# A change to a kernel

A Trainium2 kernel in raw Bass. Each change is traced through the code before it is run; then its result is given, and at the end why.

## The inputs

From the reference program:

~~~python
kernel_name = 'mk_gnn_preln_d2_gnn_r64_6a6c5a'
~~~

The reference program's inputs, by name, type and shape:

~~~text
x: float32 [100000, 48]
src: int32 [25000]
dst: int32 [25000]
edge_attr_40: float32 [25000, 40]
edge_type_8: int32 [25000]
edge_weight: float32 [25000]
edge_weight1: float32 [25000, 1]
node_type_119: int32 [100000]
node_vec: float32 [100000]
L0_gnn_W1: float32 [48, 40]
L0_gnn_b1: float32 [48]
L0_gnn_W2: float32 [48, 48]
L0_gnn_b2: float32 [48]
L0_gnn_emb: float32 [119, 32]
L0_gnn_adaptW: float32 [32, 32]
L0_gnn_gamma: float32 [48]
L0_gnn_beta: float32 [48]
L1_gnn_weight1: float32 [8, 48, 48]
L1_gnn_weight2: float32 [8, 48, 48]
L1_gnn_bias1: float32 [48]
L1_gnn_bias2: float32 [48]
~~~

## The kernel

This version passes the check below. Parts that the changes do not touch are left out, as marked.

~~~python
from contextlib import ExitStack
import concourse.bass as bass
from concourse import mybir
import numpy as np
F32 = mybir.dt.float32
I32 = mybir.dt.int32
BF16 = mybir.dt.bfloat16
ALU = mybir.AluOpType
ACT = mybir.ActivationFunctionType
AX_X = mybir.AxisListType.X
P = 128
N = 100000
E = 25000
H = 48
RAD = 40
NREL = 8
NTYPE = 119
GEMB = 32
CUTOFF = 6.0
EPS = 1e-5
TILES = 4
BE = TILES * P
NBLOCK = -(-E // BE)
COLS = NBLOCK * TILES
NR = 16
NP = NBLOCK * P * NR
NT = NP + TILES * P
NULL = N
assert NULL < NP
TW = H + 2
AW = H + 1
XW = 2 * AW
G = TILES + NR
LO = 2 * P
NHI = NP // LO
assert NHI * LO == NP
CW1 = NREL * H
KC = CW1 // P
OFF = -1.0e30
HALF = 64
PC = NR * H
HR = NR // 2
KEPT = PC + 2 * G
AHEAD = 34
ARRIVE = 8
LAG = 18
LAG1 = 4
AHEAD1 = 6
FIRST = 4
BEHIND = 2
STEPS = 14
PRERUN = FIRST + 2 * STEPS
T2S = 3
SKEW = 4
ROUNDS = NBLOCK + SKEW
assert SKEW % 2 == 0 and SKEW > T2S
FILLS = 14
RUN = 788
assert NT * XW % (FILLS * RUN) == 0
SLOTS = 4
RES = 38
POOL_SET = 15
CONSTS = 13
def place(t):
    return sum(P * (u + 1) for u in range(t))
WIN = place(TILES)
def build(nc, table, both, xt_in_dram, xn_in_dram, types, edge_src, edge_dst, src_rows, dst_rows, edge_feat, dist, norm, rel,
          w1t, b1, w2b, embt, adaptt, gamma, beta, rw1, rb1, rw2, rb2, out):
    agg0 = nc.dram_tensor("agg0", [2 * NT, AW], F32).ap()
    agg1 = nc.dram_tensor("agg1", [NT, H], F32).ap()
    kept = nc.dram_tensor("kept", [NBLOCK, P, KEPT], F32).ap()
    x_mid = nc.dram_tensor("x_mid", [NBLOCK, P, PC], F32).ap()
    low = nc.dram_tensor("low", [NBLOCK, BE], BF16).ap()
# ... lines 74 to 79 left out
    with ExitStack() as ctx:
        def sb(name, shape, dt=F32):
            return ctx.enter_context(nc.sbuf_tensor(name, shape, dt))
        def sem(name):
            return ctx.enter_context(nc.semaphore(name))
        def ring_of(make, n, name, *args):
            return [make(f"{name}_{s}", *args) for s in range(n)]
        def pair_of(make, name, *args):
            return ring_of(make, 2, name, *args)
        ident = sb("ident", [P, P])
        iota_rel = sb("iota_rel", [P, NREL])
        upto = sb("upto", [P, BE])
        eps = sb("eps", [P, 1])
        eps_sq = sb("eps_sq", [P, 1])
        gamma_b = sb("gamma_b", [P, H])
        beta_b = sb("beta_b", [P, H])
        rb2_b = sb("rb2_b", [P, H])
# ... lines 97 to 99 left out
        dst_all = sb("dst_all", [P, COLS], I32)
# ... lines 101 to 103 left out
        rows = pair_of(sb, "rows", [P, BE], I32)
        same = pair_of(sb, "same", [P, WIN])
# ... lines 106 to 130 left out
        msg1_t = sb("msg1_t", [P, BE // 2])
        msg1 = sb("msg1", [P, TILES, H])
        ahead1 = sb("ahead1", [P, TILES])
        turned1 = sb("turned1", [P, TILES])
        once1 = ring_of(sb, LAG1, "once1", [P, TILES], I32)
        sums1 = ring_of(sb, LAG1, "sums1", [P, TILES, H])
        junk_l = t2[0][:, :, :].rearrange("p r w -> p (r w)")
        junk_q = t2[1][:, :, :].rearrange("p r w -> p (r w)")
        words = t2[2][:, :, :].rearrange("p r w -> p (r w)").bitcast(I32)
        types_in = words[:, 0:2 * NHI]
        src_in = words[0:NBLOCK, 2 * NHI:2 * NHI + BE]
        low_int = words[0:NBLOCK, 2 * NHI + BE:2 * NHI + 2 * BE]
        low_sb = kept_in[0][0:NBLOCK, 0:BE // 2].bitcast(BF16)
        with ExitStack() as stage_one:
            def sb1(name, shape, dt=F32):
                return stage_one.enter_context(nc.sbuf_tensor(name, shape, dt))
# ... lines 147 to 200 left out
        def x_rows(b):
            if b < NBLOCK - RES:
                return x2[b % 2][:, :, :]
            at = (NBLOCK - 1 - b) * NR
            return x_res[:, at:at + G, :]
# ... lines 206 to 215 left out
        def psum(name, shape):
            return ctx.enter_context(nc.psum_tensor(name, shape, F32))
# ... lines 218 to 224 left out
        yrstd = ps_flat[:, G * H + G:G * H + 2 * G]
        ps_sums1 = ps_m[:, BE // 2:BE // 2 + TILES * H]
        ps_k = pair_of(psum, "ps_k", [P, 2, 512])
        ps_c = ps_k[0]
        ps_l = [ps_k[1][:, a, 0:NHI] for a in range(2)]
        ps_h1 = ps_m[0:H, :]
        ps_gate = ps_s[:, BE // 2:BE // 2 + TILES * H]
        nodes_in = ring_of(sem, ARRIVE, "nodes_in")
        rows_in = pair_of(sem, "rows_in")
        feat_in = pair_of(sem, "feat_in")
        lows_in = pair_of(sem, "lows_in")
        xt_in = pair_of(sem, "xt_in")
        xn_in = pair_of(sem, "xn_in")
        kept_stored = pair_of(sem, "kept_stored")
# ... lines 239 to 244 left out
        names = ("idx_in consts_in types_in_done src_in_done rw1_in rb1_in wide_set agg1_set low_stored added0 added1 "
# ... lines 246 to 249 left out
                 "h1_done gate_in_done gate_done glog_done raw_done msum_done msg_done weight_done sums_done "
                 "sums_copied "
                 "asum_done ac_done asq_done arl_done avar_done arsum_done astd_done apc_done "
                 "tot_done rtot_done ktot_done u_done y_done ysq_done yssq_done yvar_done ystd_done yrstd_done ynrm_done "
                 "ygam_done x2_done x2b_done stat_done cen_done sq_done evar_done estd_done erstd_done rel_done "
                 "h2_done h2t_done h2t_copied k0_done k1_done k2_done relu0_done relu1_done relu2_done m1_done m1_copied "
                 "m1t_done msg1_done same1_done turned1_done once1_done sums1_done sums1_copied "
                 "x_beta_done out_done").split()
        S = {n: sem(n) for n in names}
        def need(eng, semaphore, value):
            if value > 0:
                eng.wait_ge(semaphore, value)
        def uses(b, slots):
            return b // slots + 1
        def rows_of(i):
            return slice(0 if i < NBLOCK else TILES, G if i >= SKEW else TILES)
        def chunk_uses(i):
            return len(range(i, SKEW - 1, -T2S))
        blk = ctx.enter_context(nc.Block())
        @blk.sync
        def _(sp):
            def bc(a, n):
                return a.rearrange("(o n) -> o n", o=1).to_broadcast([P, n])
            def load_feat(b):
                need(sp, S["h1_done"], b - 1)
                sp.dma_start(feat[b % 2][:, :], edge_feat[b]).then_inc(feat_in[b % 2], 16)
            def load_rows(b):
                need(sp, S["same_done"], b - 1)
                sp.dma_start(rows[b % 2][:, :], src_rows[b:b + 1, :].to_broadcast([P, BE])).then_inc(rows_in[b % 2], 16)
            def load_lows(b):
                need(sp, S["low_hot_done"], b - 1)
                sp.dma_start(lows[b % 2][:, :], low[b:b + 1, :].to_broadcast([P, BE])).then_inc(lows_in[b % 2], 16)
            def load_xt(c):
                need(sp, S["c_done"], c - 1)
                need(sp, S["dc_done"], c - 1)
                sp.dma_start(xt[c % 2][0:2 * H, 0:HR // 2 * P], xt_in_dram[c]).then_inc(xt_in[c % 2], 16)
                sp.dma_start(xn[c % 2][:, :], xn_in_dram[c]).then_inc(xn_in[c % 2], 16)
            sp.dma_start(dst_all[:, :], edge_dst).then_inc(S["idx_in"], 16)
            sp.dma_start(src_in[:, :], src_rows).then_inc(S["src_in_done"], 16)
            sp.dma_start(src_all[:, :], edge_src).then_inc(S["idx_in"], 16)
# ... lines 290 to 325 left out
            for b in range(NBLOCK):
# ... lines 327 to 338 left out
                sp.dma_start(kept[b], kept_out[b % 2][:, :]).then_inc(kept_stored[b % 2], 16)
            sp.wait_ge(kept_stored[0], 16 * uses(NBLOCK - 1, 2))
            sp.wait_ge(kept_stored[1], 16 * uses(NBLOCK - 2, 2))
            sp.wait_ge(S["added0"], 16 * COLS)
            def load_wide(i):
                s = i % T2S
                if i - T2S >= SKEW:
                    sp.wait_ge(S["x2_done"], i - T2S + 1)
                sp.dma_start(t2[s][:, TILES:G, :].rearrange("p r w -> p (r w)"), wide_chunks[i - SKEW]).then_inc(chunk_in[s], 16)
            def load_kept(i):
                s = i % T2S
                sp.wait_ge(S["x2_done"], i - T2S + 1)
                sp.dma_start(kept_in[s][:, TILES * H:TILES * H + KEPT], kept[i - SKEW]).then_inc(kept_got[s], 16)
            def load_rows1(b):
                need(sp, S["same1_done"], b - 1)
                sp.dma_start(rows[b % 2][:, :], dst_rows[b:b + 1, :].to_broadcast([P, BE])).then_inc(rows_in[b % 2], 16)
            load_rows1(0)
            load_rows1(1)
            for i in range(SKEW, SKEW + T2S):
                load_wide(i)
            for i in range(ROUNDS):
                if 2 <= i < NBLOCK:
                    load_rows1(i)
                sp.wait_ge(S["x2_done"], i + 1)
                c, j = i - SKEW, i + T2S
                if 0 <= c < NBLOCK - RES:
                    sp.dma_start(x_mid[c], x2[c % 2][:, TILES:G, :].rearrange("p r w -> p (r w)")).then_inc(x_stored[c % 2], 16)
                if SKEW <= j < ROUNDS:
                    load_kept(j)
# ... lines 368 to 371 left out
            def load_mid(b):
                if b < NBLOCK - RES:
                    sp.dma_start(x_last[b % SLOTS][:, :], x_mid[b]).then_inc(last_in[b % SLOTS], 16)
# ... lines 375 to 386 left out
        def _(pool):
            def room(b):
                need(pool, S["hdst_done"], b - AHEAD + 1)
                need(pool, S["weight_done"], b - AHEAD + 1)
            def gather(b):
                room(b)
                for t in range(TILES):
                    gather_tile(b, t)
            def gather_tile(b, t):
                s = b % AHEAD
                c = b * TILES + t
                if t == 0:
                    need(pool, nodes_in[b % ARRIVE], 16 * TILES * (b // ARRIVE))
                pool.indirect_dma_start(nodes[s][:, t, :], None, table,
                                        bass.IndirectOffsetOnAxis(ap=dst_all[:, c:c + 1], axis=0)).then_inc(nodes_in[b % ARRIVE], 16)
            nc.gpsimd.memset(ident[:, :], 0.0).then_inc(S["pool_set"], 1)
            nc.gpsimd.memset(upto[:, :], 1.0).then_inc(S["pool_set"], 1)
            nc.gpsimd.memset(centre[:, :], -1.0 / H).then_inc(S["pool_set"], 1)
            nc.gpsimd.iota(iota_lo[:, :], pattern=[[P, 2]], base=0, channel_multiplier=1,
                           allow_small_or_imprecise_dtypes=True).then_inc(S["pool_set"], 1)
            pool.wait_ge(S["idx_in"], 32)
            gather(0)
            nc.gpsimd.iota(iota_hi[:, :], pattern=[[1, NHI]], base=0, channel_multiplier=0,
                           allow_small_or_imprecise_dtypes=True).then_inc(S["pool_set"], 1)
            nc.gpsimd.iota(iota_type[:, :], pattern=[[1, NTYPE]], base=0, channel_multiplier=0,
                           allow_small_or_imprecise_dtypes=True).then_inc(S["pool_set"], 1)
            nc.gpsimd.iota(iota_rel[:, :], pattern=[[1, NREL]], base=0, channel_multiplier=0,
                           allow_small_or_imprecise_dtypes=True).then_inc(S["pool_set"], 1)
            nc.gpsimd.iota(turn0_all[:, :], pattern=[[0, NBLOCK], [2 * P, TILES]], base=2 * NP + 1, channel_multiplier=2,
                           allow_small_or_imprecise_dtypes=True).then_inc(S["pool_set"], 1)
            nc.gpsimd.iota(turn1_all[:, :], pattern=[[0, NBLOCK], [P, TILES]], base=NP, channel_multiplier=1,
                           allow_small_or_imprecise_dtypes=True).then_inc(S["pool_set"], 1)
            nc.gpsimd.memset(gate_in[0][:, :], 1.0).then_inc(S["pool_set"], 1)
            nc.gpsimd.memset(gate_in[1][:, :], 1.0).then_inc(S["pool_set"], 1)
            nc.gpsimd.memset(half_pi[:, :], float(np.pi / 2)).then_inc(S["pool_set"], 1)
            nc.gpsimd.memset(eps[:, :], EPS).then_inc(S["pool_set"], 1)
            nc.gpsimd.memset(eps_sq[:, :], EPS * EPS).then_inc(S["pool_set"], 1)
            nc.gpsimd.memset(rw1_sb[:, :], OFF).then_inc(S["pool_set"], 1)
            pool.wait_ge(S["pool_set"], POOL_SET)
            nc.gpsimd.affine_select(out=ident[:, :], in_=ident[:, :], compare_op=ALU.not_equal, fill=1.0, base=0,
                                    pattern=[[-1, P]], channel_multiplier=1).then_inc(S["pool_set"], 1)
            nc.gpsimd.affine_select(out=upto[:, BE - P:BE], in_=upto[:, BE - P:BE], compare_op=ALU.is_ge, fill=0.0,
                                    base=0, pattern=[[-1, P]], channel_multiplier=1).then_inc(S["pool_set"], 1)
            nc.gpsimd.affine_select(out=centre[:, 0:H], in_=centre[:, 0:H], compare_op=ALU.is_ge, fill=0.0, base=H - 1,
                                    pattern=[[0, H]], channel_multiplier=-1).then_inc(S["pool_set"], 1)
            nc.gpsimd.affine_select(out=centre[:, H:2 * H], in_=centre[:, H:2 * H], compare_op=ALU.is_ge, fill=0.0, base=-H,
                                    pattern=[[0, H]], channel_multiplier=1).then_inc(S["pool_set"], 1)
            nc.gpsimd.memset(rw2_sb[:, :, :], 0.0).then_inc(S["pool_set"], 1)
            nc.gpsimd.memset(h2[:, :, :], 0.0).then_inc(S["pool_set"], 1)
            def add0(b, t):
                c = b * TILES + t
                if t == 0:
                    need(pool, S["added0"], 16 * c)
                pool.indirect_dma_start(agg0, bass.IndirectOffsetOnAxis(ap=once[b % LAG][:, t:t + 1], axis=0),
                                        sums[b % LAG][:, t, :], None, compute_op=ALU.add).then_inc(S["added0"], 16)
            for b in range(1, FIRST):
                gather(b)
# ... lines 444 to 460 left out
            def gather_wide(b, t):
                c = b * TILES + t
                if t == 0:
                    need(pool, S["x2_done"], b - T2S + 1)
                pool.indirect_dma_start(t2[b % T2S][:, t, :], None, wide,
                                        bass.IndirectOffsetOnAxis(ap=src_all[:, c:c + 1], axis=0)).then_inc(ends_in[b % T2S], 16)
            def add1(b, t):
                c = b * TILES + t
                if t == 0:
                    pool.wait_ge(S["once1_done"], b + 1)
                    pool.wait_ge(S["sums1_copied"], b + 1)
                    need(pool, S["added1"], 16 * c)
                pool.indirect_dma_start(agg1, bass.IndirectOffsetOnAxis(ap=once1[b % LAG1][:, t:t + 1], axis=0),
                                        sums1[b % LAG1][:, t, :], None, compute_op=ALU.add).then_inc(S["added1"], 16)
# ... lines 475 to 486 left out
        def _(pe):
# ... lines 488 to 494 left out
            def centred(c):
                need(pe, xt_in[c % 2], 16 * uses(c, 2))
                need(pe, S["rl_done"], c)
                need(pe, S["sqd_done"], c)
                for q in range(HR // 2):
                    last = mm(ps_c[:, 0, q * 2 * H:(q + 1) * 2 * H], xt[c % 2][0:2 * H, q * P:(q + 1) * P], centre[:, :],
                              start=True, stop=True)
                last.then_inc(S["c_done"], 1)
            def lookup(b, t):
                if t == 0:
                    pe.wait_ge(S["low_hot_done"], b + 1)
                need(pe, S["zsel_done"], b * TILES + t - 1)
                mm(ps_l[t % 2], low_hot[:, 0, t * P:(t + 1) * P], types_lo[:, 0, :], start=True, stop=False)
                mm(ps_l[t % 2], low_hot[:, 1, t * P:(t + 1) * P], types_lo[:, 1, :], start=False,
                   stop=True).then_inc(S["low_done"], 1)
            def h1(b):
                pe.wait_ge(feat_in[b % 2], 16 * uses(b, 2))
                need(pe, S["gate_in_done"], b)
                mm(ps_h1, w1t_sb[:, :], feat[b % 2][:, :], start=True, stop=True).then_inc(S["h1_done"], 1)
            def sums_within(ps, width, kept_same, m):
                for t in range(TILES):
                    for v in range(t, TILES):
                        at = place(v) + t * P
                        last = mm(ps[:, t * width:(t + 1) * width], kept_same[:, at:at + P], m[:, v, :],
                                  start=(v == t), stop=(v == TILES - 1))
                return last
            def sums0(b):
                pe.wait_ge(S["msg_done"], b + 1)
                pe.wait_ge(S["weight_done"], b + 1)
                pe.wait_ge(S["same_done"], b + 1)
                need(pe, S["sums_copied"], b)
                pe.wait_ge(S["glog_done"], b + 1)
                sums_within(ps_s, AW, same[b % 2], msg[b % 2]).then_inc(S["sums_done"], 1)
# ... lines 528 to 556 left out
                if b + 1 < NBLOCK:
                    h1(b + 1)
                    centred(b + 1)
            sums0(NBLOCK - 1)
            pe.wait_ge(S["rw1_in"], 3 * 16)
            pe.wait_ge(S["rb1_in"], 2 * 16 * NREL)
            for b in range(2, NBLOCK + 3):
                e, f = b - 2, b - 3
                if e < NBLOCK:
                    need(pe, S["msg1_done"], f)
                    pe.wait_ge(S["rel_done"], e + 1)
                    pe.wait_ge(S["h2_done"], e + 1)
                    need(pe, S["h2t_copied"], e)
# ... lines 570 to 573 left out
                if f >= 0:
                    pe.wait_ge(S["m1_copied"], f + 1)
                    need(pe, S["msg1_done"], f)
                    for t in range(TILES // 2):
                        last = nc.tensor.transpose(ps_t[:, BE // 2 + t * P:BE // 2 + (t + 1) * P], msg1_t[:, t * P:(t + 1) * P], ident[:, :])
                    last.then_inc(S["m1t_done"], 1)
                if e < NBLOCK:
                    pe.wait_ge(S["h2t_copied"], e + 1)
                    for k in range(KC):
                        if k == 0:
                            need(pe, S["relu2_done"], e)
                        if k == 1:
                            need(pe, S["relu1_done"], e)
                        if k == 2:
                            pe.wait_ge(S["relu0_done"], e + 1)
                        for h in range(2):
                            last = mm(ps_k[k % 2][:, h, 0:BE // 2], rw1_sb[HALF * h:HALF * h + H + NREL, k * P:(k + 1) * P],
                                      h2_t[HALF * h:HALF * h + H + NREL, :], start=True, stop=True)
                        last.then_inc(S[f"k{k}_done"], 1)
                if f >= 0:
                    pe.wait_ge(S["same1_done"], f + 1)
                    pe.wait_ge(S["msg1_done"], f + 1)
                    need(pe, S["sums1_copied"], f)
                    pe.wait_ge(S["m1_copied"], f + 1)
                    sums_within(ps_sums1, H, same[f % 2], msg1).then_inc(S["sums1_done"], 1)
                if e < NBLOCK:
                    need(pe, S["m1_copied"], e)
                    for k in range(KC):
                        pe.wait_ge(S[f"relu{k}_done"], e + 1)
                        for h in range(2):
                            last = mm(ps_m[HALF * h:HALF * (h + 1), 0:BE // 2], rw2_sb[:, k, :], hid1[:, k, h, :],
                                      start=(k == 0), stop=(k == KC - 1))
                    last.then_inc(S["m1_done"], 1)
        @blk.scalar
        def _(act):
            A = nc.scalar.activation
            act.wait_ge(S["pool_set"], POOL_SET)
            act.wait_ge(S["vec_set"], 5)
            A(cw_b[:, :], cw_a[:, :], ACT.Sin, bias=half_pi[:, :], scale=-float(np.pi) / CUTOFF).then_inc(S["act_set"], 1)
            act.wait_ge(S["consts_in"], 16 * CONSTS)
            def hidden(c):
                s = c % 2
                act.wait_ge(S["c_done"], c + 1)
                need(act, S["pc_done"], c - 1)
                need(act, S["var_d_done"], c - 1)
                A(sqd[s][:, 0:HR, :].rearrange("p r f -> p (r f)"), ps_c[:, 0, 0:HR * H], ACT.Square)
                A(rl[s][:, 0:HR, :].rearrange("p r f -> p (r f)"), ps_c[:, 0, 0:HR * H], ACT.Relu)
                act.wait_ge(S["dc_done"], c + 1)
                A(sqd[s][:, HR:NR, :], dc[:, :, :], ACT.Square).then_inc(S["sqd_done"], 1)
                A(rl[s][:, HR:NR, :], dc[:, :, :], ACT.Relu).then_inc(S["rl_done"], 1)
            def gate_hidden(b):
                act.wait_ge(S["h1_done"], b + 1)
                need(act, S["gate_done"], b - 1)
                A(gate_in[b % 2][0:H, :], ps_h1, ACT.Silu, bias=b1_sb[0:H, :], scale=1.0).then_inc(S["gate_in_done"], 1)
            def sums0_copy(b):
                act.wait_ge(S["sums_done"], b + 1)
                need(act, S["added0"], 16 * TILES * (b - LAG + 1))
                nc.scalar.copy(sums[b % LAG][:, :, :].rearrange("p t w -> p (t w)"), ps_s[:, 0:TILES * AW]).then_inc(S["sums_copied"], 1)
            gate_hidden(0)
            hidden(0)
            for b in range(NBLOCK):
                act.wait_ge(nodes_in[b % ARRIVE], 16 * TILES * uses(b, ARRIVE))
                need(act, S["sums_done"], b - 1)
                nc.scalar.copy(msg[b % 2][:, :, H:AW], nodes[b % AHEAD][:, :, H:H + 1]).then_inc(S["weight_done"], 1)
# ... lines 638 to 647 left out
                need(act, kept_stored[b % 2], 16 * (b // 2))
                A(kept_out[b % 2][:, PC:PC + G], kept_out[b % 2][:, PC + G:KEPT], ACT.Sqrt, bias=eps[:, :], scale=1.0 / H).then_inc(S["std_done"], 1)
                if b + 1 < NBLOCK:
                    gate_hidden(b + 1)
                    hidden(b + 1)
            sums0_copy(NBLOCK - 1)
            for b in range(-1, ROUNDS):
                a, e, f = b + 1, b - 1, b - 2
                g = b - 3
                r = rows_of(b)
                if 0 <= f < NBLOCK:
                    need(act, S["m1t_done"], g + 1)
                    act.wait_ge(S["h2t_done"], f + 1)
                    need(act, S["k2_done"], f)
                    nc.scalar.copy(h2_t[:, :], ps_t[:, 0:BE // 2]).then_inc(S["h2t_copied"], 1)
                if 0 <= g < NBLOCK:
                    act.wait_ge(S["m1t_done"], g + 1)
                    need(act, S["sums1_done"], g)
                    for t in range(TILES):
                        c = g * TILES + t
                        last = A(msg1[:, t, :], ps_t[:, BE // 2 + t * HALF:BE // 2 + t * HALF + H], ACT.Copy, scale=norm_all[:, c:c + 1])
                    last.then_inc(S["msg1_done"], 1)
                if a < NBLOCK:
                    act.wait_ge(S["ac_done"], a + 1)
                    need(act, S["avar_done"], a)
                    A(asq[:, :, :], ac[:, :, :], ACT.Square).then_inc(S["asq_done"], 1)
                    need(act, S["apc_done"], a)
                    A(arl[:, :, :], ac[:, :, :], ACT.Relu).then_inc(S["arl_done"], 1)
                if 0 <= f < NBLOCK:
                    act.wait_ge(S["k0_done"], f + 1)
                    need(act, S["m1_done"], f)
                    A(hid1[:, 0, :, :], ps_k[0][:, :, 0:BE // 2], ACT.Relu).then_inc(S["relu0_done"], 1)
                if 0 <= e < NBLOCK:
                    act.wait_ge(S["cen_done"], e + 1)
                    need(act, S["evar_done"], e)
                    A(sq[:, :, :], cen[:, :, :], ACT.Square).then_inc(S["sq_done"], 1)
                if 0 <= f < NBLOCK:
                    act.wait_ge(S["k1_done"], f + 1)
                    A(hid1[:, 1, :, :], ps_k[1][:, :, 0:BE // 2], ACT.Relu).then_inc(S["relu1_done"], 1)
                    act.wait_ge(S["k2_done"], f + 1)
                    A(hid1[:, 2, :, :], ps_k[0][:, :, 0:BE // 2], ACT.Relu).then_inc(S["relu2_done"], 1)
                if 0 <= b:
                    act.wait_ge(S["y_done"], b + 1)
                    need(act, S["yssq_done"], b)
                    A(ysq[:, r, :], y[:, r, :], ACT.Square).then_inc(S["ysq_done"], 1)
                if a < NBLOCK:
                    act.wait_ge(S["avar_done"], a + 1)
                    need(act, kept_got[a % T2S], 16 * chunk_uses(a))
                    var_at = TILES * H + PC + G
                    A(kept_in[a % T2S][:, var_at - G:var_at - G + TILES], kept_in[a % T2S][:, var_at:var_at + TILES], ACT.Sqrt, bias=eps[:, :],
                      scale=1.0 / H).then_inc(S["astd_done"], 1)
                if 0 <= e < NBLOCK:
                    act.wait_ge(S["evar_done"], e + 1)
                    need(act, S["erstd_done"], e)
                    A(estd[:, :], evar[:, :], ACT.Sqrt, bias=eps[:, :], scale=1.0 / H).then_inc(S["estd_done"], 1)
                if 0 <= b:
                    act.wait_ge(S["yvar_done"], b + 1)
                    need(act, S["yrstd_done"], b)
                    A(ystd[:, r], yvar[:, r], ACT.Sqrt, bias=eps_sq[:, :], scale=1.0 / H).then_inc(S["ystd_done"], 1)
                if 0 <= e < NBLOCK:
                    act.wait_ge(S["erstd_done"], e + 1)
                    need(act, S["h2t_done"], e)
                    for t in range(TILES):
                        last = A(h2[:, t, 0:H], cen[:, t, :], ACT.Relu, scale=erstd[:, t:t + 1])
                    last.then_inc(S["h2_done"], 1)
                if 0 <= f < NBLOCK:
                    act.wait_ge(S["m1_done"], f + 1)
                if 0 <= g < NBLOCK:
                    act.wait_ge(S["sums1_done"], g + 1)
                    need(act, S["added1"], 16 * TILES * (g - LAG1 + 1))
                    nc.scalar.copy(sums1[g % LAG1][:, :, :].rearrange("p t w -> p (t w)"), ps_sums1).then_inc(S["sums1_copied"], 1)
                if 0 <= f < NBLOCK:
                    need(act, S["m1t_done"], f)
                    nc.scalar.copy(msg1_t[:, :], ps_m[:, 0:BE // 2]).then_inc(S["m1_copied"], 1)
            for b in range(NBLOCK):
                s = b % SLOTS
                act.wait_ge(S["out_done"], b + 1)
                act.dma_start(out_chunks[b], out_sb[s][:, :]).then_inc(out_stored[s], 16)
        @blk.vector
        def _(dve):
            V = nc.vector
            def cols(a, n):
                return a.unsqueeze(2).to_broadcast([P, a.shape[1], n])
            def each(a, n):
                return a.unsqueeze(1).to_broadcast([P, n, a.shape[1]])
            dve.wait_ge(S["src_in_done"], 16)
            V.tensor_scalar(low_int[:, :], src_in[:, :], LO - 1, None, ALU.bitwise_and).then_inc(S["low_set"], 1)
            dve.wait_ge(S["low_set"], 1)
            V.tensor_copy(low_sb[:, :], low_int[:, :]).then_inc(S["low_set"], 1)
            dve.wait_ge(S["types_in_done"], 16)
            V.tensor_copy(types_lo[:, :, :].rearrange("p k n -> p (k n)"), types_in[:, :])
            dve.wait_ge(S["idx_in"], 32)
            V.tensor_scalar(hi_int[:, :], src_all[:, :], 8, None, ALU.logical_shift_right).then_inc(S["keys_set"], 1)
            V.tensor_scalar(key_all[:, :], src_all[:, :], 2.0, 1.0, ALU.mult, ALU.add).then_inc(S["keys_set"], 1)
            dve.wait_ge(S["keys_set"], 2)
            V.tensor_copy(hi_all[:, :], hi_int[:, :]).then_inc(S["keys_set"], 1)
            dve.wait_ge(S["pool_set"], POOL_SET)
            V.tensor_tensor(turn0_all[:, :], turn0_all[:, :], key_all[:, :], ALU.subtract).then_inc(S["keys_set"], 1)
            V.tensor_tensor(turn1_all[:, :], turn1_all[:, :], dst_all[:, :], ALU.subtract).then_inc(S["keys_set"], 1)
            dve.wait_ge(S["consts_in"], 16 * CONSTS)
            dve.wait_ge(S["pe_set"], 1)
            V.tensor_copy(ada[:, :], ps_t[0:GEMB, 0:NTYPE]).then_inc(S["vec_set"], 1)
            dve.wait_ge(S["pe_set"], 2)
            V.tensor_copy(q_sb[:, :], ps_q[0:NTYPE, 0:NTYPE]).then_inc(S["vec_set"], 1)
            V.tensor_copy(bias_rows[:, :, :], each(rb2_b[:, :], NR)).then_inc(S["vec_set"], 1)
            dve.wait_ge(S["pool_set"], POOL_SET + 4)
            V.tensor_tensor(centre[:, :], centre[:, :], ident[0:2 * H, 0:2 * H], ALU.add).then_inc(S["vec_set"], 1)
            V.tensor_scalar(cw_all[:, :], dist_sb[:, :], -1.0, CUTOFF, ALU.mult, ALU.min).then_inc(S["act_set"], 1)
            V.tensor_scalar(cw_b[:, :], dist_sb[:, :], CUTOFF, None, ALU.min).then_inc(S["act_set"], 1)
            dve.wait_ge(S["act_set"], 2)
            V.tensor_tensor(cw_a[:, :], cw_all[:, :], cw_b[:, :], ALU.max).then_inc(S["vec_set"], 1)
            def low_masks(b):
                dve.wait_ge(lows_in[b % 2], 16 * uses(b, 2))
                need(dve, S["low_done"], b * TILES)
                for k in range(2):
                    last = V.tensor_scalar(low_hot[:, k, :], lows[b % 2][:, :], iota_lo[:, k:k + 1], None, ALU.is_equal)
                last.then_inc(S["low_hot_done"], 1)
            def type_of(b, t):
                c = b * TILES + t
                dve.wait_ge(S["low_done"], c + 1)
                V.scalar_tensor_tensor(out=junk_l[:, t * NHI:(t + 1) * NHI], in0=iota_hi[:, :], scalar=hi_all[:, c:c + 1], in1=ps_l[t % 2],
                                       op0=ALU.is_equal, op1=ALU.mult, accum_out=zs_all[:, c:c + 1]).then_inc(S["zsel_done"], 1)
            dve.wait_ge(S["keys_set"], 5)
            low_masks(0)
            for t in range(TILES):
                type_of(0, t)
            dve.wait_ge(S["act_set"], 3)
            V.tensor_scalar(cw_a[:, :], cw_b[:, :], 1.0, 0.5, ALU.add, ALU.mult).then_inc(S["act_set"], 1)
            dve.wait_ge(S["act_set"], 4)
            V.scalar_tensor_tensor(out=cw_all[:, :], in0=dist_sb[:, :], scalar=CUTOFF, in1=cw_a[:, :],
                                   op0=ALU.is_lt, op1=ALU.mult).then_inc(S["act_set"], 1)
            dve.wait_ge(S["act_set"], 5)
            dve.wait_ge(S["pool_set"], POOL_SET + 6)
            def same_up_to(b, keys, counts, t0=0, t1=TILES):
                for t in range(t0, t1):
                    n = P * (t + 1)
                    at = place(t)
                    last = V.scalar_tensor_tensor(out=same[b % 2][:, at:at + n], in0=rows[b % 2][:, 0:n],
                                                  scalar=keys[:, b * TILES + t:b * TILES + t + 1], in1=upto[:, BE - n:BE],
                                                  op0=ALU.is_equal, op1=ALU.mult, accum_out=counts[:, t:t + 1])
                return last
            def dense_sum(c):
                dve.wait_ge(xn_in[c % 2], 16 * uses(c, 2))
                V.tensor_reduce(dsum[:, :], xn[c % 2][:, :].rearrange("p (r f) -> p r f", f=H), AX_X, ALU.add).then_inc(S["dsum_done"], 1)
            def dense_centre(c):
                dve.wait_ge(S["dsum_done"], c + 1)
                need(dve, S["rl_done"], c)
                need(dve, S["sqd_done"], c)
                V.scalar_tensor_tensor(out=dc[:, :, :], in0=cols(dsum[:, :], H), scalar=-1.0 / H,
                                       in1=xn[c % 2][:, :].rearrange("p (r f) -> p r f", f=H), op0=ALU.mult, op1=ALU.add).then_inc(S["dc_done"], 1)
            dense_sum(0)
            dense_centre(0)
            for b in range(NBLOCK):
# ... lines 801 to 842 left out
                V.scalar_tensor_tensor(out=kept_out[s][:, 0:PC].rearrange("p (r f) -> p r f", r=NR), in0=cols(rsum[:, :], H),
                                       scalar=-1.0 / H, in1=rl[s][:, :, :], op0=ALU.mult, op1=ALU.add).then_inc(S["pc_done"], 1)
                dve.wait_ge(S["std_done"], b + 1)
                V.reciprocal(rstd[:, :], kept_out[s][:, PC:PC + TILES]).then_inc(S["rstd_done"], 1)
# ... lines 847 to 855 left out
                dve.wait_ge(S["coef_done"], b + 1)
                V.tensor_tensor(coef_r[:, :], coef[:, :], rstd[:, :], ALU.mult).then_inc(S["coef_r_done"], 1)
                if b + 1 < NBLOCK:
                    type_of(b + 1, 2)
# ... lines 860 to 864 left out
                V.scalar_tensor_tensor(out=hdst[:, :, :], in0=ec[:, :, :], scalar=0.0, in1=cols(coef_r[:, :], H), op0=ALU.max,
                                       op1=ALU.mult).then_inc(S["hdst_done"], 1)
                dve.wait_ge(S["hdst_done"], b + 1)
                dve.wait_ge(S["glog_done"], b + 1)
                V.tensor_tensor(raw[:, :, :], glog[:, :, :], hdst[:, :, :], ALU.mult).then_inc(S["raw_done"], 1)
                dve.wait_ge(S["raw_done"], b + 1)
                V.tensor_reduce(msum[:, :], raw[:, :, :], AX_X, ALU.add).then_inc(S["msum_done"], 1)
                dve.wait_ge(S["msum_done"], b + 1)
                need(dve, S["sums_done"], b - 1)
                V.scalar_tensor_tensor(out=msg[s][:, :, 0:H], in0=cols(msum[:, :], H), scalar=-1.0 / H, in1=raw[:, :, :], op0=ALU.mult,
                                       op1=ALU.add).then_inc(S["msg_done"], 1)
            S2 = TILES * H
            ST, ES = S2 + PC, S2 + PC + G
            for b in range(-1, ROUNDS):
                a, e, d = b + 1, b - 1, b - 2
                yes = 0 <= b
                edges, dense = 0 <= b < NBLOCK, SKEW <= b
                r = rows_of(b)
                n = r.stop - r.start
                c = b - SKEW
                dest = x_rows(c) if dense else x2[b % 2]
# ... lines 886 to 889 left out
                if yes:
                    if dense:
                        dve.wait_ge(chunk_in[b % T2S], 16 * chunk_uses(b))
                    V.tensor_scalar(tot[:, r], on[:, r, XW - 1:XW].rearrange("p r o -> p (r o)"), 1e-8, None, ALU.max).then_inc(S["tot_done"], 1)
                if a < NBLOCK:
                    dve.wait_ge(ends_in[a % T2S], 16 * TILES * uses(a, T2S))
                    V.tensor_reduce(asum[:, :], on_a[:, 0:TILES, 0:H], AX_X, ALU.add).then_inc(S["asum_done"], 1)
                if yes:
# ... lines 898 to 902 left out
                if yes:
# ... lines 904 to 906 left out
                    if edges:
                        dve.wait_ge(S["astd_done"], b + 1)
                    V.tensor_tensor(ktot[:, r], rtot[:, r], kin[:, ST:ST + G][:, r], ALU.mult).then_inc(S["ktot_done"], 1)
                if a < NBLOCK:
                    dve.wait_ge(S["asum_done"], a + 1)
                    need(dve, S["arl_done"], a)
                    V.scalar_tensor_tensor(out=ac[:, :, :], in0=cols(asum[:, :], H), scalar=-1.0 / H, in1=on_a[:, 0:TILES, 0:H],
                                           op0=ALU.mult, op1=ALU.add).then_inc(S["ac_done"], 1)
                if yes:
                    dve.wait_ge(S["ktot_done"], b + 1)
                    need(dve, S["x2_done"], b)
                    V.tensor_tensor(v[:, r, :], on[:, r, AW:AW + H], cols(ktot[:, r], H), ALU.mult).then_inc(S["u_done"], 1)
                if 0 <= e < NBLOCK:
                    dve.wait_ge(S["stat_done"], e + 1)
# ... lines 921 to 927 left out
                if yes:
                    dve.wait_ge(S["u_done"], b + 1)
                    if edges:
                        dve.wait_ge(S["apc_done"], b + 1)
                    need(dve, S["ysq_done"], b)
                    V.tensor_tensor(y[:, r, :], v[:, r, :], kin[:, 0:S2 + PC].rearrange("p (r f) -> p r f", f=H)[:, r, :], ALU.add).then_inc(S["y_done"], 1)
                if 0 <= d < NBLOCK:
                    dve.wait_ge(rows_in[d % 2], 16 * (uses(NBLOCK - 1 - d % 2, 2) + uses(d, 2)))
                    need(dve, S["sums1_done"], d - 1)
                    same_up_to(d, dst_all, ahead1).then_inc(S["same1_done"], 1)
                if a < NBLOCK:
                    dve.wait_ge(S["asq_done"], a + 1)
                    need(dve, kept_got[a % T2S], 16 * chunk_uses(a))
                    V.tensor_reduce(kin_a[:, ES:ES + TILES], asq[:, :, :], AX_X, ALU.add).then_inc(S["avar_done"], 1)
                    dve.wait_ge(S["arl_done"], a + 1)
                    V.tensor_reduce(arsum[:, :], arl[:, :, :], AX_X, ALU.add).then_inc(S["arsum_done"], 1)
                if 0 <= e < NBLOCK:
                    dve.wait_ge(S["sq_done"], e + 1)
                    need(dve, S["estd_done"], e)
                    V.tensor_reduce(evar[:, :], sq[:, :, :], AX_X, ALU.add).then_inc(S["evar_done"], 1)
                if yes:
                    dve.wait_ge(S["ysq_done"], b + 1)
                    V.tensor_reduce(yssq[:, r], ysq[:, r, :], AX_X, ALU.add).then_inc(S["yssq_done"], 1)
                if 0 <= d < NBLOCK:
                    dve.wait_ge(S["same1_done"], d + 1)
                    V.scalar_tensor_tensor(out=turned1[:, :], in0=ahead1[:, :], scalar=1.0, in1=turn1_all[:, d * TILES:(d + 1) * TILES],
                                           op0=ALU.is_gt, op1=ALU.mult).then_inc(S["turned1_done"], 1)
                if yes:
                    dve.wait_ge(S["yssq_done"], b + 1)
                    if edges:
                        dve.wait_ge(S["avar_done"], b + 1)
                    need(dve, S["ystd_done"], b)
                    V.scalar_tensor_tensor(out=yvar[:, r], in0=kin[:, ES:ES + G][:, r], scalar=EPS, in1=yssq[:, r], op0=ALU.mult,
                                           op1=ALU.add).then_inc(S["yvar_done"], 1)
                if a < NBLOCK:
                    dve.wait_ge(S["arsum_done"], a + 1)
                    V.scalar_tensor_tensor(out=kin_a[:, 0:S2].rearrange("p (t f) -> p t f", f=H), in0=cols(arsum[:, :], H),
                                           scalar=-1.0 / H, in1=arl[:, :, :], op0=ALU.mult, op1=ALU.add).then_inc(S["apc_done"], 1)
                if 0 <= e < NBLOCK:
                    dve.wait_ge(S["estd_done"], e + 1)
                    V.reciprocal(erstd[:, :], estd[:, :]).then_inc(S["erstd_done"], 1)
                if 0 <= d < NBLOCK:
                    dve.wait_ge(S["turned1_done"], d + 1)
                    need(dve, S["added1"], 16 * TILES * (d - LAG1 + 1))
                    V.tensor_tensor(once1[d % LAG1][:, :], dst_all[:, d * TILES:(d + 1) * TILES], turned1[:, :], ALU.add).then_inc(S["once1_done"], 1)
                if yes:
                    dve.wait_ge(S["ystd_done"], b + 1)
                    V.reciprocal(yrstd[:, r], ystd[:, r]).then_inc(S["yrstd_done"], 1)
                    dve.wait_ge(S["yrstd_done"], b + 1)
                    V.tensor_tensor(v[:, r, :], y[:, r, :], cols(yrstd[:, r], H), ALU.mult).then_inc(S["ynrm_done"], 1)
                    dve.wait_ge(S["ynrm_done"], b + 1)
                    V.tensor_tensor(v[:, r, :], v[:, r, :], each(gamma_b[:, :], n), ALU.mult).then_inc(S["ygam_done"], 1)
                    dve.wait_ge(S["ygam_done"], b + 1)
                    if 0 <= c < NBLOCK - RES:
# ... lines 982 to 998 left out
def kernel(**inputs):
# ... lines 1000 to 1003 left out
    def edges(v, fill=0):
        full = np.full((ep,), fill, v.dtype)
        full[:E] = v.reshape(-1)
        return full.reshape(NBLOCK, TILES, P)
    def columns(v):
        return v.transpose(2, 0, 1).reshape(P, COLS)
# ... lines 1010 to 1018 left out
    both = np.zeros((NT, XW), np.float32)
# ... lines 1020 to 1050 left out
    for name, v in arrays.items():
        v = np.ascontiguousarray(v)
        given[f"in_{name}"] = v
        aps.append(nc.dram_tensor(f"in_{name}", v.shape, mybir.dt.from_np(v.dtype), kind="ExternalInput").ap())
    out = nc.dram_tensor("out_0", (NP, H), F32, kind="ExternalOutput").ap()
# ... lines 1056 to 1059 left out
~~~

## The check

Each version is built for the chip and then run in the instruction-level simulator with its race detector on. The run must end, and the outputs must be finite and agree with the reference within bounds. A version can fail by a data race, a semaphore race, a deadlock, NaN or inf, wrong values, a read of memory that it has not written, or a refusal by the build. The simulator fills memory that was never written with NaN and refuses most reads of bytes that still belong to an earlier tile. The race detector takes semaphore waits and drains, with what follows from them, as order. Queue order serves between TensorE's matmuls and transposes, except in the row-tile case below; on another engine it does not order a compute instruction's write after an earlier compute instruction's read, whatever the distance. It also counts as data races, when nothing orders them, two engines on one PSUM bank and 32-partition quadrant, reads included; two matmuls from different row tiles of one tiling mode into one bank and quadrant; and two Pool instructions in which different Q7 cores both read or both write the same 16 partitions, the cores being counted from each operand's start partition. A wait on an engine's compute instruction covers its earlier compute instructions. Most reads of SBUF or PSUM bytes last written under another tensor's name are refused, padding included.

## Change 1, to the kernel above

~~~diff
--- before.py
+++ after.py
@@ -59,8 +59,13 @@
 assert NT * XW % (FILLS * RUN) == 0
 SLOTS = 4
 RES = 38
-POOL_SET = 15
+POOL_SET = 16
 CONSTS = 13
+GROUP = 4
+NBITS = 32
+assert GROUP * NBITS == P
+GROUPS = -(-NBLOCK // GROUP)
+APART = -2.0 * NBITS
 def place(t):
     return sum(P * (u + 1) for u in range(t))
 WIN = place(TILES)
@@ -87,6 +92,9 @@
         def pair_of(make, name, *args):
             return ring_of(make, 2, name, *args)
         ident = sb("ident", [P, P])
+        ident_bf = sb("ident_bf", [P, P], BF16)
+        later = sb("later", [P, P], BF16)
+        bit_of = sb("bit_of", [P, 1], I32)
         iota_rel = sb("iota_rel", [P, NREL])
         upto = sb("upto", [P, BE])
         eps = sb("eps", [P, 1])
@@ -134,6 +142,7 @@
         turned1 = sb("turned1", [P, TILES])
         once1 = ring_of(sb, LAG1, "once1", [P, TILES], I32)
         sums1 = ring_of(sb, LAG1, "sums1", [P, TILES, H])
+        signs = [upto[:, :].bitcast(BF16)[:, k * BE:(k + 1) * BE] for k in range(2)]
         junk_l = t2[0][:, :, :].rearrange("p r w -> p (r w)")
         junk_q = t2[1][:, :, :].rearrange("p r w -> p (r w)")
         words = t2[2][:, :, :].rearrange("p r w -> p (r w)").bitcast(I32)
@@ -228,7 +237,9 @@
         ps_c = ps_k[0]
         ps_l = [ps_k[1][:, a, 0:NHI] for a in range(2)]
         ps_h1 = ps_m[0:H, :]
+        ps_dots = [ps_k[1][:, 0, 0:P], ps_k[1][:, 0, P:3 * P], ps_k[1][:, 1, 0:3 * P], ps_k[1][:, 0, 0:BE]]
         ps_gate = ps_s[:, BE // 2:BE // 2 + TILES * H]
+        keys_in = pair_of(sem, "keys_in")
         nodes_in = ring_of(sem, ARRIVE, "nodes_in")
         rows_in = pair_of(sem, "rows_in")
         feat_in = pair_of(sem, "feat_in")
@@ -253,7 +264,7 @@
                  "tot_done rtot_done ktot_done u_done y_done ysq_done yssq_done yvar_done ystd_done yrstd_done ynrm_done "
                  "ygam_done x2_done x2b_done stat_done cen_done sq_done evar_done estd_done erstd_done rel_done "
                  "h2_done h2t_done h2t_copied k0_done k1_done k2_done relu0_done relu1_done relu2_done m1_done m1_copied "
-                 "m1t_done msg1_done same1_done turned1_done once1_done sums1_done sums1_copied "
+                 "m1t_done msg1_done bits_done signs_done dots_done same1_done turned1_done once1_done sums1_done sums1_copied "
                  "x_beta_done out_done").split()
         S = {n: sem(n) for n in names}
         def need(eng, semaphore, value):
@@ -349,16 +360,19 @@
                 s = i % T2S
                 sp.wait_ge(S["x2_done"], i - T2S + 1)
                 sp.dma_start(kept_in[s][:, TILES * H:TILES * H + KEPT], kept[i - SKEW]).then_inc(kept_got[s], 16)
-            def load_rows1(b):
-                need(sp, S["same1_done"], b - 1)
-                sp.dma_start(rows[b % 2][:, :], dst_rows[b:b + 1, :].to_broadcast([P, BE])).then_inc(rows_in[b % 2], 16)
-            load_rows1(0)
-            load_rows1(1)
+            def load_keys(k):
+                need(sp, S["signs_done"], k - 1)
+                for q in range(GROUP):
+                    b = min(k * GROUP + q, NBLOCK - 1)
+                    sp.dma_start(rows[k % 2][q * NBITS:(q + 1) * NBITS, :],
+                                 dst_rows[b:b + 1, :].to_broadcast([NBITS, BE])).then_inc(keys_in[k % 2], 16)
+            load_keys(0)
+            load_keys(1)
             for i in range(SKEW, SKEW + T2S):
                 load_wide(i)
             for i in range(ROUNDS):
-                if 2 <= i < NBLOCK:
-                    load_rows1(i)
+                if i % GROUP == 2 and 2 <= i // GROUP + 2 < GROUPS:
+                    load_keys(i // GROUP + 2)
                 sp.wait_ge(S["x2_done"], i + 1)
                 c, j = i - SKEW, i + T2S
                 if 0 <= c < NBLOCK - RES:
@@ -404,6 +418,7 @@
             nc.gpsimd.memset(centre[:, :], -1.0 / H).then_inc(S["pool_set"], 1)
             nc.gpsimd.iota(iota_lo[:, :], pattern=[[P, 2]], base=0, channel_multiplier=1,
                            allow_small_or_imprecise_dtypes=True).then_inc(S["pool_set"], 1)
+            nc.gpsimd.iota(bit_of[:, :], pattern=[[0, 1]], base=0, channel_multiplier=1).then_inc(S["pool_set"], 1)
             pool.wait_ge(S["idx_in"], 32)
             gather(0)
             nc.gpsimd.iota(iota_hi[:, :], pattern=[[1, NHI]], base=0, channel_multiplier=0,
@@ -560,6 +575,11 @@
             sums0(NBLOCK - 1)
             pe.wait_ge(S["rw1_in"], 3 * 16)
             pe.wait_ge(S["rb1_in"], 2 * 16 * NREL)
+            def key_dots(b, t):
+                at = slice(b % GROUP * NBITS, (b % GROUP + 1) * NBITS)
+                bits = signs[b // GROUP % 2]
+                mm(ps_dots[t], bits[at, t * P:(t + 1) * P], bits[at, 0:(t + 1) * P], start=True, stop=False)
+                mm(ps_dots[t][:, t * P:(t + 1) * P], ident_bf[:, :], later[:, :], start=False, stop=True).then_inc(S["dots_done"], 1)
             for b in range(2, NBLOCK + 3):
                 e, f = b - 2, b - 3
                 if e < NBLOCK:
@@ -583,7 +603,7 @@
                         if k == 0:
                             need(pe, S["relu2_done"], e)
                         if k == 1:
-                            need(pe, S["relu1_done"], e)
+                            need(pe, S["same1_done"], TILES * e)
                         if k == 2:
                             pe.wait_ge(S["relu0_done"], e + 1)
                         for h in range(2):
@@ -591,12 +611,16 @@
                                       h2_t[HALF * h:HALF * h + H + NREL, :], start=True, stop=True)
                         last.then_inc(S[f"k{k}_done"], 1)
                 if f >= 0:
-                    pe.wait_ge(S["same1_done"], f + 1)
+                    pe.wait_ge(S["same1_done"], TILES * (f + 1))
                     pe.wait_ge(S["msg1_done"], f + 1)
                     need(pe, S["sums1_copied"], f)
                     pe.wait_ge(S["m1_copied"], f + 1)
                     sums_within(ps_sums1, H, same[f % 2], msg1).then_inc(S["sums1_done"], 1)
                 if e < NBLOCK:
+                    pe.wait_ge(S["signs_done"], e // GROUP + 1)
+                    pe.wait_ge(S["relu1_done"], e + 1)
+                    for t in range(TILES - 1):
+                        key_dots(e, t)
                     need(pe, S["m1_copied"], e)
                     for k in range(KC):
                         pe.wait_ge(S[f"relu{k}_done"], e + 1)
@@ -604,6 +628,8 @@
                             last = mm(ps_m[HALF * h:HALF * (h + 1), 0:BE // 2], rw2_sb[:, k, :], hid1[:, k, h, :],
                                       start=(k == 0), stop=(k == KC - 1))
                     last.then_inc(S["m1_done"], 1)
+                    pe.wait_ge(S["same1_done"], TILES * e + 2)
+                    key_dots(e, TILES - 1)
         @blk.scalar
         def _(act):
             A = nc.scalar.activation
@@ -651,6 +677,14 @@
                     gate_hidden(b + 1)
                     hidden(b + 1)
             sums0_copy(NBLOCK - 1)
+            def same1_copy(b, t):
+                act.wait_ge(S["dots_done"], b * TILES + t + 1)
+                if t == 0:
+                    need(act, S["sums1_done"], b - 1)
+                    need(act, S["turned1_done"], b)
+                n = P * (t + 1)
+                A(same[b % 2][:, place(t):place(t) + n], ps_dots[t], ACT.Relu, bias=1.0 - NBITS,
+                  accum_out=ahead1[:, t:t + 1]).then_inc(S["same1_done"], 1)
             for b in range(-1, ROUNDS):
                 a, e, f = b + 1, b - 1, b - 2
                 g = b - 3
@@ -690,6 +724,9 @@
                     act.wait_ge(S["y_done"], b + 1)
                     need(act, S["yssq_done"], b)
                     A(ysq[:, r, :], y[:, r, :], ACT.Square).then_inc(S["ysq_done"], 1)
+                if 0 <= f < NBLOCK:
+                    same1_copy(f, 0)
+                    same1_copy(f, 1)
                 if a < NBLOCK:
                     act.wait_ge(S["avar_done"], a + 1)
                     need(act, kept_got[a % T2S], 16 * chunk_uses(a))
@@ -711,6 +748,7 @@
                         last = A(h2[:, t, 0:H], cen[:, t, :], ACT.Relu, scale=erstd[:, t:t + 1])
                     last.then_inc(S["h2_done"], 1)
                 if 0 <= f < NBLOCK:
+                    same1_copy(f, 2)
                     act.wait_ge(S["m1_done"], f + 1)
                 if 0 <= g < NBLOCK:
                     act.wait_ge(S["sums1_done"], g + 1)
@@ -719,6 +757,7 @@
                 if 0 <= f < NBLOCK:
                     need(act, S["m1t_done"], f)
                     nc.scalar.copy(msg1_t[:, :], ps_m[:, 0:BE // 2]).then_inc(S["m1_copied"], 1)
+                    same1_copy(f, 3)
             for b in range(NBLOCK):
                 s = b % SLOTS
                 act.wait_ge(S["out_done"], b + 1)
@@ -751,6 +790,9 @@
             V.tensor_copy(q_sb[:, :], ps_q[0:NTYPE, 0:NTYPE]).then_inc(S["vec_set"], 1)
             V.tensor_copy(bias_rows[:, :, :], each(rb2_b[:, :], NR)).then_inc(S["vec_set"], 1)
             dve.wait_ge(S["pool_set"], POOL_SET + 4)
+            V.tensor_copy(ident_bf[:, :], ident[:, :])
+            V.tensor_scalar(bit_of[:, :], bit_of[:, :], NBITS - 1, None, ALU.bitwise_and)
+            V.tensor_scalar(later[:, :], upto[:, BE - P:BE], -APART, APART, ALU.mult, ALU.add)
             V.tensor_tensor(centre[:, :], centre[:, :], ident[0:2 * H, 0:2 * H], ALU.add).then_inc(S["vec_set"], 1)
             V.tensor_scalar(cw_all[:, :], dist_sb[:, :], -1.0, CUTOFF, ALU.mult, ALU.min).then_inc(S["act_set"], 1)
             V.tensor_scalar(cw_b[:, :], dist_sb[:, :], CUTOFF, None, ALU.min).then_inc(S["act_set"], 1)
@@ -876,7 +918,7 @@
             S2 = TILES * H
             ST, ES = S2 + PC, S2 + PC + G
             for b in range(-1, ROUNDS):
-                a, e, d = b + 1, b - 1, b - 2
+                a, e, d = b + 1, b - 1, b - 3
                 yes = 0 <= b
                 edges, dense = 0 <= b < NBLOCK, SKEW <= b
                 r = rows_of(b)
@@ -931,10 +973,10 @@
                         dve.wait_ge(S["apc_done"], b + 1)
                     need(dve, S["ysq_done"], b)
                     V.tensor_tensor(y[:, r, :], v[:, r, :], kin[:, 0:S2 + PC].rearrange("p (r f) -> p r f", f=H)[:, r, :], ALU.add).then_inc(S["y_done"], 1)
-                if 0 <= d < NBLOCK:
-                    dve.wait_ge(rows_in[d % 2], 16 * (uses(NBLOCK - 1 - d % 2, 2) + uses(d, 2)))
-                    need(dve, S["sums1_done"], d - 1)
-                    same_up_to(d, dst_all, ahead1).then_inc(S["same1_done"], 1)
+                if 0 <= b < NBLOCK + GROUP - 1 and b % GROUP == 1:
+                    dve.wait_ge(S["bits_done"], b // GROUP + 1)
+                    V.tensor_scalar(signs[b // GROUP % 2], rows[b // GROUP % 2][:, :], 2.0, -1.0, ALU.mult,
+                                    ALU.add).then_inc(S["signs_done"], 1)
                 if a < NBLOCK:
                     dve.wait_ge(S["asq_done"], a + 1)
                     need(dve, kept_got[a % T2S], 16 * chunk_uses(a))
@@ -949,9 +991,15 @@
                     dve.wait_ge(S["ysq_done"], b + 1)
                     V.tensor_reduce(yssq[:, r], ysq[:, r, :], AX_X, ALU.add).then_inc(S["yssq_done"], 1)
                 if 0 <= d < NBLOCK:
-                    dve.wait_ge(S["same1_done"], d + 1)
+                    dve.wait_ge(S["same1_done"], TILES * (d + 1))
                     V.scalar_tensor_tensor(out=turned1[:, :], in0=ahead1[:, :], scalar=1.0, in1=turn1_all[:, d * TILES:(d + 1) * TILES],
                                            op0=ALU.is_gt, op1=ALU.mult).then_inc(S["turned1_done"], 1)
+                if 0 <= b < NBLOCK and b % GROUP == 0:
+                    k = b // GROUP
+                    dve.wait_ge(keys_in[k % 2], 16 * GROUP * uses(k, 2))
+                    need(dve, S["dots_done"], GROUP * TILES * (k - 1))
+                    V.tensor_scalar(rows[k % 2][:, :], rows[k % 2][:, :], bit_of[:, :], 1, ALU.logical_shift_right,
+                                    ALU.bitwise_and).then_inc(S["bits_done"], 1)
                 if yes:
                     dve.wait_ge(S["yssq_done"], b + 1)
                     if edges:
~~~

### Trace

1. The diff, hunk by hunk.
- Constants: POOL_SET 15 to 16; GROUP 4, NBITS 32, GROUPS = ceil(49/4) = 13, APART = -64.
- New SBUF: `ident_bf`, `later` (bf16, 256 B each per partition) and `bit_of` (4 B).
- `signs` views the bytes of `upto` as two bf16 halves of 512 columns.
- `ps_dots` names four regions of `ps_k[1]`; semaphores `keys_in`, `bits_done`, `signs_done`, `dots_done` are new.
- sync: `load_keys` replaces `load_rows1`, four 32-partition loads per group into `rows[k % 2]`.
- Pool: one more iota, for `bit_of`.
- PE: `key_dots`; the k1 guard and the `sums_within` guard now count `same1_done` in fours.
- ACT: `same1_copy`, four per block, with `ahead1` as accumulator output.
- DVE: setup of the three constants; `d` becomes b - 3; `same_up_to` is replaced by bits and signs steps.

2. Does POOL_SET still match? Increments before the wait: ident, upto, centre, iota_lo, bit_of, iota_hi, iota_type, iota_rel, turn0, turn1, two gate_in, half_pi, eps, eps_sq, rw1. That is 16. The four affine_selects make 20 = POOL_SET + 4, so DVE reads finished `ident` and `upto`. The count agrees.

3. Are the constants right? `upto[:, BE-P:BE]` is 1 for j <= p, else 0. `later` is 64x - 64: 0 for j <= p, -64 for j > p, exact in bf16. `bit_of` becomes p & 31. Its readers come after DVE waits on its own later increments (`act_set` 5), which cover the earlier writes. PE reads `ident_bf` and `later` only after `signs_done`, a later DVE instruction.

4. Does the arithmetic give the old mask? Each partition shifts the key by p & 31 and keeps one bit; int32 shift and mask on raw bits is exact by the Trainium skill's page on DVE scalar operands. Signs are 2x - 1. The dot over 32 bits is 32 for equal keys and at most 30 otherwise. With bias -31, Relu gives 1 or 0; positions after p get -64 and give 0. The product is `out[p, j]` = tile t's key p against key j, the same orientation as before, and the accumulator output gives the count. Values are right.

5. Is overwriting `upto` safe? Its last printed readers are stage-one `same_up_to` calls and the `later` setup, both on DVE. DVE afterwards waits on `hdst_done`, `raw_done` and `msum_done`, its own later increments, so those reads are covered before the first signs write at b = 1. The view stays in the same tensor's name.

6. Loads and slot reuse. k = 0, 1 load at the start, after `added0` reached its full count, which covers stage-one reads of `rows`. At i = 2, k = 2 needs `signs_done` >= 1; at i = 42, k = 12 needs 11. Each slot has its own `keys_in`: a fill adds 64, and DVE waits 64 * uses. Bits run at b = 0, 4, ..., 48 (13 groups), signs at 1, 5, ..., 49 (13). Signs of group k replace group k - 2; the bits wait is `dots_done` >= 16(k - 1), exactly all blocks of group k - 2. This closes.

7. Can the engines deadlock? PE block e issues dots 0 to 2 after `relu1_done` e + 1, then m1, then waits `same1_done` 4e + 2 before dot 3. ACT makes copies 0 and 1 after relu2 and ysq, copy 2 before waiting on m1, and copy 3 after m1_copied. Copy 0 of block f needs `turned1_done` f; DVE makes turned1 for f - 1 in round f + 2, waiting on `same1_done` 4f from the previous ACT round, and on ysq which ACT issues before the copies. No cycle appears in the printed lines. For e = 48, signs of group 12 are made in DVE round 49, and ACT reaches the copies in round 50.

8. PSUM banks. `ps_k[1]` is [P, 2, 512] fp32, so each `[:, a, :]` is one 2 KiB bank. Dot 0 uses bank a = 0, columns 0:128. Dot 1 uses bank a = 0, columns 128:384. Dot 2 uses bank a = 1. Dot 3 takes bank a = 0 again. Could dot 3 overwrite unread values? PE waits `same1_done` 4e + 2, so copies 0 and 1 are done. Dot 2's bank has no other user until the next k1, that of block e + 1, which waits `same1_done` 4(e + 1). Both close.

9. What orders copy 0 against dot 1, which share bank a = 0? PE runs
`for t in range(TILES - 1): key_dots(e, t)`
with no wait between t = 0 and t = 1. Each last matmul adds 1 to `dots_done`. ACT runs
`act.wait_ge(S["dots_done"], b * TILES + t + 1)`.
For block 0, t = 0 this is `dots_done` >= 1, met as soon as dot 0 completes. PE is then at the two dot 1 matmuls, writing partitions 0 to 127 of bank a = 0, while ACT reads `ps_dots[0]`, all partitions of that bank.

10. Does another wait close it? The others in copy 0 are `sums1_done` b - 1 and `turned1_done` b, both about earlier blocks. Earlier in that ACT round are `k2_done`, issued before the dots, and `y_done`, whose DVE chain needs nothing from dot 1. In the other direction, PE's next `same1_done` wait stands after dots 0 to 2 and m1. Thus the read and the write are unordered for every block: middle block 24 waits 97 while dot 1 brings 98; block 48 waits 193 against 194. The Trainium skill's PSUM page counts disjoint columns of one bank and quadrant as a collision, and the check counts them as a data race.

11. Remaining places. First-matmul flags: dot 1's start clears the bank's bits after dot 0's group has closed, with data kept, so no value is lost. Row tiles: a block's K = 32 matmuls stay on one row tile, the K = 128 matmul is another tiling mode, and blocks are separated by `same1_done`. The immediate bias of -31 is a form the Trainium skill's ScalarE page allows; how the builder materialises it is not printed.

12. Forecast. Values, counts and the wait graph hold. The fault is ACT's copy of dot 0 against PE's dot 1 in one bank and all quadrants, in every block, starting with block 0. A data race should be reported first. The smaller doubt is a build refusal over the float bias.

Verdict before the run: it fails with a data race (chance of passing: 5 in 100).

### Result

The version failed with a data race.

~~~text
PsumBankConflict: PSUM bank conflict (core 0): Activation READ(ps_k_1) and the earlier PE WRITE(ps_k_1) both use PSUM bank 6, partitions 0-31, and nothing orders them: the earlier instruction is PE instruction #1729 and engine Activation is only synchronized with PE instructions through #1727.
Prior Instruction I-6802 :  PE Matmult out=[dt.float32@ps_k_1_set+256:[[1024, 128], [1, 128]]] in=[dt.bfloat16@later_set:[[128, 128], [1, 128]], dt.bfloat16@ident_bf_set:[[128, 128], [1, 128]]] start_tensor_calc=False stop_tensor_calc=True tile_size=(128, 128) tile_position=(0, 0)  update:S[dots_done]++1
Current Instruction I-10829 : ACT Activation wait:S[dots_done]>=1 out=[dt.float32@same_0_set:[[1280, 128], [1, 128]], dt.float32@ahead1_set:[[4, 128], [1, 1]]] in=[dt.float32@ps_k_1_set:[[1024, 128], [1, 128]], -31, 1, 0] func=ActivationFunctionType.Relu  update:S[same1_done]++1
~~~

## Trying a fix

Steps 9 and 10 found it: PE #1729 is dot 1's closing matmul at column 256 of `ps_k_1`, bank 6, while ACT's `dots_done` >= 1 covers only #1727, dot 0. Copy 0 must wait for dot 1, the bank's last write before `same1_done` holds PE back.

~~~diff
--- before.py
+++ after.py
@@ -679,5 +679,5 @@
             sums0_copy(NBLOCK - 1)
             def same1_copy(b, t):
-                act.wait_ge(S["dots_done"], b * TILES + t + 1)
+                act.wait_ge(S["dots_done"], b * TILES + max(t + 1, 2))
                 if t == 0:
                     need(act, S["sums1_done"], b - 1)
~~~

Copy 0 now waits for 4b + 2, so both dots in the shared bank are finished; dot 3 still waits for copies 0 and 1. Copy 2 reads the other bank, which k1 next writes after all four copies. PE issues dot 1 without needing copy 0, so no deadlock arises, and no space is added. The remaining risk is a fault hidden behind this one, such as a wait in a left-out line that the moved `d` upsets. Chance of passing: 85 in 100.

The patched version passed the check.

The run confirms that no second fault in the check lay behind the first; the patched version was not run on a chip. The patch cures the fault: it adds the missing order and nothing beyond it, since copies 1 to 3 keep their waits. It gives up only the overlap of copy 0 with dot 1. A PE wait for copy 0 before `key_dots(e, 1)` would be another place to mend.

## Why change 1 failed

The rule that decides the case stands in the check and on the Trainium skill's PSUM page: two engines must not be in one bank and 32-partition quadrant unordered. Before the change, the mask was made by DVE in SBUF, and in the second stage the printed users of `ps_k[1]` were the k1 matmuls and ACT's Relu, kept apart by `k1_done` and `relu1_done`. On trn2 the page's measured overlap raises `PSUM_COLLISION` (status 1004) and mostly gives the reader wrong data, so an overlap here would do harm (this kernel on a chip: not run).

The trace in hindsight. The forecast was right by the right cause; steps 8 to 10 decided it. The recount agrees: 4 * 24 + 1 = 97 and 4 * 48 + 1 = 193 are the waits, 98 and 194 the values dot 1 brings; 13 groups; POOL_SET 16. The pass of the patched version settles, for the check, step 11's doubt over the immediate bias and step 7's wait graph, which rested on printed lines only. Step 5 rested partly on unseen lines for other uses of `upto`; the pass agrees with it. The trace named no second certain fault.

To carry over. When PE fills several regions of one PSUM bank back to back in the same 32-partition quadrants and another engine drains them one by one, check that each drain's wait covers every write to that bank and those quadrants issued before PE next waits on the drain, not only the region drained.
